# A change to a kernel

A Trainium2 kernel in raw Bass for eight cores. Each change is traced through the code before it is run; then its result is given, and at the end why.

## The inputs

From the reference program:

~~~python
kernel_name = 'mk_recurrent_d1_jaxref_1024_4e6351'
~~~

The reference program's inputs, by name, type and shape, before any split over the cores:

~~~text
L0_attn_x: float32 [2, 8192, 1024]
L0_attn_Wq: float32 [1024, 1024]
L0_attn_bq: float32 [1024]
L0_attn_Wk: float32 [1024, 1024]
L0_attn_bk: float32 [1024]
L0_attn_Wv: float32 [1024, 1024]
L0_attn_bv: float32 [1024]
L0_attn_Wo: float32 [1024, 1024]
L0_attn_bo: float32 [1024]
L0_ffn_W_fc: float32 [4096, 1024]
L0_ffn_ln_w: float32 [4096]
L0_ffn_ln_b: float32 [4096]
L0_ffn_W_proj: float32 [1024, 4096]
~~~

## The kernel

This version passes the check below. Parts that the changes do not touch are left out, as marked.

~~~python
import numpy as np
from contextlib import ExitStack
import ml_dtypes
import concourse.bass as bass
import concourse.mybir as mybir
F32 = mybir.dt.float32
BF16 = mybir.dt.bfloat16
AF = mybir.ActivationFunctionType
ALU = mybir.AluOpType
AXX = mybir.AxisListType.X
D = 1024
HP = 8
FF = 4096
HCN = FF // 128
SEQ = 8192
NG = SEQ // 512
# ... lines 17 to 19 left out
def build():
    nc = bass.Bass("TRN2", target_bir_lowering=False)
    def inp(name, shape, dt=F32):
        return nc.dram_tensor(name, shape, dt, kind="ExternalInput").ap()
    x_kv = inp("x_kv", [SEQ, D])
    Wq_p = inp("Wq_p", [D, D])
    Wk_p = inp("Wk_p", [D, D])
    Wv = inp("Wv", [D, D])
    Wo = inp("Wo", [D, D])
    bq_c = inp("bq_c", [128, 8])
    bk_c = inp("bk_c", [128, 8])
    bv_c = inp("bv_c", [128, 8])
# ... lines 32 to 34 left out
    lnw_i = inp("lnw", [128, HCN])
    lnb_i = inp("lnb", [128, HCN])
    tabk = inp("tabk", [NG, 128, 4096], BF16)
    tabq = inp("tabq", [4, 128, 4096], BF16)
    ind_i = inp("ind", [128, 1024], BF16)
    mask_i = inp("mask", [128, 512], BF16)
    y = nc.dram_tensor("y", [OWN, D], F32, kind="ExternalOutput").ap()
    K_dram = nc.dram_tensor("K_dram", [HP, 128, SEQ], BF16).ap()
    V_dram = nc.dram_tensor("V_dram", [HP, 128, 64 * 192], BF16).ap()
# ... lines 44 to 49 left out
    S = nc.alloc_semaphore
# ... lines 51 to 54 left out
    masks = sb("masks", [128, 512], BF16)
    bqc = sb("bqc", [128, 8])
    bkc = sb("bkc", [128, 8])
    bvc = sb("bvc", [128, 8])
    lnwc = sb("lnwc", [128, HCN])
    lnbc = sb("lnbc", [128, HCN])
    uacc = sb("uacc", [16, 4])
    udiag = sb("udiag", [16, 16])
    bias8 = sb("bias8", [128, 8])
    gsum = sb("gsum", [128, 64])
    gs2 = sb("gs2", [128, 2])
    thr = sb("thr", [128, 4])
    Q_sb = sb("Q_sb", [128, HP * OWN], BF16)
    psS = [es.enter_context(nc.psum_tensor(f"psS{i}", [128, 1024], F32)) for i in range(2)]
    pb = [es.enter_context(nc.psum_tensor(f"pb{i}", [128, 512], F32)) for i in range(4)]
# ... lines 70 to 91 stand in the diff
    rst = [sbA(f"rst{i}", [128, 4]) for i in range(2)]
    esA.close()
    esW = ExitStack()
    acc1 = esW.enter_context(nc.sbuf_tensor("acc1", [128, D], F32))
    acc0 = esW.enter_context(nc.sbuf_tensor("acc0", [128, D], F32))
    zb = [esW.enter_context(nc.sbuf_tensor(f"zb{i}", [128, D], F32)) for i in range(3)]
    wo_sb = esW.enter_context(nc.sbuf_tensor("wo_sb", [128, 8 * D], BF16))
    esB = ExitStack()
    sbB = lambda name, shape, dt=F32: esB.enter_context(nc.sbuf_tensor(name, shape, dt))
    xn5 = sbB("xn5", [128, 4 * 4096], BF16)
    wfc = [sbB(f"wfc{i}", [128, D], BF16) for i in range(3)]
    zst = [sbB(f"zst{i}", [128, 512]) for i in range(4)]
    wfb = [sbB(f"wfb{i}", [128, D]) for i in range(3)]
# ... lines 105 to 118 left out
    t1 = [sbD(f"t1{i}", [128, 512]) for i in range(2)]
    hsq = [sbD(f"hsq{i}", [128, D], BF16) for i in range(2)]
    hs = sbD("hs", [128, D])
    hs1 = sbD("hs1", [128, 256])
    hq1 = sbD("hq1", [128, 512])
    xf = [sbD(f"xf{i}", [128, D]) for i in range(2)]
    out = [sbD(f"out{i}", [128, D]) for i in range(2)]
    meanc = sbD("meanc", [128, 16])
    negmu = sbD("negmu", [128, 16])
    varc = sbD("varc", [128, 16])
    rstdc = sbD("rstdc", [128, 16])
    bob = sbD("bob", [128, D])
    esD.close()
# ... lines 132 to 137 stand in the diff
    q_x = [S(f"q_x{i}") for i in range(4)]
    s_bst = S("bn_stats_done")
    s_mv = S("mean_var_done")
    s_lnv = S("ln_of_var")
    s_rst = S("rstd_done")
    s_xn = S("x_normed")
    s_tr = S("x_transposed")
    s_xev = S("xnT_copied")
    s_xo = S("own_xnT_kept")
    q_xn = S("q_xn")
    q_tab = [S("q_tab0"), S("q_tab1")]
    s_k = S("qk_projected")
    s_kev = S("qk_copied")
    s_m = S("rope_products")
    s_rope = S("rotated")
    s_sq = S("squared")
    s_ind = S("norms_summed")
    s_uk = S("k_norms_maxed")
    s_uq = S("q_norms_maxed")
    q_ko = [S("q_ko0"), S("q_ko1")]
    s_v = S("v_projected")
    s_vev = S("v_copied")
    q_vo = [S("q_vo0"), S("q_vo1")]
    q_g = [S("q_g0"), S("q_g1")]
    s_gabs = S("gabs_summed")
    s_gd = S("gamma_dve")
    s_gp = S("gamma_pe")
    s_bd = S("bound_dve")
# ... lines 166 to 206 left out
    KU = lambda g, p: 4 * g + 4 * (g // 4) + p
    QU = lambda s, p: 20 * s + 16 + p
    NU = 80
    NST = [16 * s + 10 for s in range(4)]
    UNITS = [(q, s) for q in range(8) for s in range(4)]
    G0 = [0]
    for q, s in UNITS:
        G0.append(G0[-1] + NST[s])
    NSTEP = G0[-1]
# ... lines 216 to 227 left out
    for G in range(NSTEP):
        u, k = STEPS[G][0], G - G0[STEPS[G][0]]
        at = G + 2 if u == 0 else max(G + 2, G0[u] + 4 + k // 2)
        AV1[at].append(G)
        AV2[at + 1].append(G)
    NB = 4 * HCN
# ... lines 234 to 236 left out
    for G in range(NSTEP):
        k, n = G - G0[STEPS[G][0]], FILL[-1]
        if G < hold or k < 2 or 4 <= k < 7 or len(STEPS[G][3]) == 2:
            more = 0
        elif k < 4:
            more = 2 * k - 2
        else:
            more = 2 if n % 16 < 8 or n % 8 in (0, 3, 6) else 1
        more = min(more, 8 - n % 8, 8 * (NB + 1) - n)
        FILL.append(n + more)
        if more and (n + more) % 8 == 0:
# ... lines 248 to 254 left out
    for u in range(31):
        at = max(at, G0[u + 1] + 2)
# ... lines 257 to 261 left out
    for G in range(NSTEP):
# ... lines 263 to 276 left out
        PREP[G] = todo.pop(0)
        if not todo:
            ends.append(G)
    assert len(ORDER) == 64 and not todo
    TILE_AT = [ORDER.index(j) for j in range(64)]
    FREE_AT = {G0[4 * q + 3] + min(16 * r + 15, NST[3] - 1): (q + 1, r) for q in range(7) for r in range(4)}
    tr_ps = [psS[0][:, 0:512].bitcast(BF16), psS[0][:, 512:1024].bitcast(BF16)]
    kA, kB = psS[1][:, 0:512], psS[1][:, 512:1024]
    v0, v1 = pb[0], pb[1]
    ku, qu = pb[2], pb[3]
    cA, cB = pb[0], pb[1]
    fps = [pb[2], pb[3]]
# ... lines 289 to 294 stand in the diff
        e.wait_ge(s_xo, NG)
        e.wait_ge(s_gabs, 64)
        e.wait_ge(s_uk, 2 * NG)
        e.wait_ge(s_bd, 4)
        e.wait_ge(s_gd, 3)
        e.wait_ge(q_ko[0], 16 * 32)
        e.wait_ge(q_ko[1], 16 * 32)
        e.wait_ge(q_vo[0], 16 * 8)
        e.wait_ge(q_vo[1], 16 * 8)
        e.wait_ge(q_xn, 16 * 4)
    def attn_over(e):
        e.wait_ge(s_pv, NSTEP)
# ... lines 307 to 316 left out
    def sync_program(e):
        def load_x(g, sub):
            if g:
                e.wait_ge(s_xn, 4 * (g - 1) + sub + 1)
            r0 = 512 * g + 128 * sub
            e.dma_start(out=xt[:, sub * D:(sub + 1) * D], in_=x_kv[r0:r0 + 128, :]).then_inc(q_x[sub], 16)
        def load_tab(t):
            s, r = divmod(t, 5)
            if t >= 2:
                e.wait_ge(s_rope, 4 * (t - 1))
            src = tabq[s] if r == 4 else tabk[4 * s + r]
            e.dma_start(out=tab[t % 2][:], in_=src).then_inc(q_tab[t % 2], 16)
        def store_k(g, p):
            n = 4 * g + p
# ... lines 331 to 349 stand in the diff
            if g + 2 < NG:
                load_x(g + 2, 0)
                load_x(g + 2, 1)
            store_k(g, 1)
            if g + 2 < NG:
                load_x(g + 2, 2)
                load_x(g + 2, 3)
            store_k(g, 2)
# ... lines 358 to 376 stand in the diff
            for n in BLOCKS_AT.get(G, []):
                hc, tt = divmod(n, 4)
                e.wait_ge(s_zc, n + 1)
                e.dma_start(out=z_dram[hc, :, tt * 512:(tt + 1) * 512], in_=zst[n % 4][:]).then_inc(q_z[n % 4], 16)
            if G in FREE_AT:
                e.wait_ge(s_pv, G + 1)
                load_kv(*FREE_AT[G])
        ffn1_over(e)
        prep_over(e)
        for i in range(8):
            e.dma_start(out=wpp[:].rearrange("p (c n) -> p c n", c=HCN)[:, 4 * i:4 * i + 4, :],
                        in_=wp_dram.rearrange("c p n -> p c n")[:, 4 * i:4 * i + 4, :]).then_inc(q_w2, 16)
# ... lines 389 to 400 left out
                load_xf(tc + 2)
        e.wait_ge(q_y[0], 16 * 8)
        e.wait_ge(q_y[1], 16 * 8)
    def gpsimd_program(e):
        e.memset(identb[:], 0.0).then_inc(s_const, 1)
        e.wait_ge(s_const, 1)
        e.affine_select(out=identb[:], in_=identb[:], compare_op=ALU.not_equal, fill=1.0, base=0,
                        pattern=[[-1, 128]], channel_multiplier=1)
        e.memset(epscol[:], LN_EPS)
        e.memset(uacc[:], 0.0).then_inc(s_const, 1)
        wv = lambda w: w.rearrange("(c p) n -> p c n", p=128)
        wsv = lambda w: w[:].rearrange("p (c n) -> p c n", c=8)
# ... lines 413 to 421 stand in the diff
            ms = e.memset(Vst[i][:].rearrange("p (c v) -> p c v", v=192)[:, :, 64:128], 1.0)
        ms.then_inc(s_const, 1)
        def load_g(j):
            if j >= 2:
                e.wait_ge(s_gabs, j - 1)
            src = WfT[j] if j < 32 else WpT[j - 32]
            e.dma_start(out=gt[j % 2][:], in_=src).then_inc(q_g[j % 2], 16)
        for g in range(NG):
            s, k = divmod(g, 4)
            e.wait_ge(s_xev, 4 * g + 1)
            if k == 0 and s >= 2:
                e.wait_ge(s_k, QU(s - 2, 3) + 1)
                e.wait_ge(q_xn, 16 * (s - 1))
            e.tensor_copy(out=xo[s % 2][:].rearrange("p (f t) -> p f t", f=8)[:, :, 128 * k:128 * (k + 1)],
                          in_=xnT[g % 2][:].rearrange("p (f t) -> p f t", f=8)[:, :, 0:128]).then_inc(s_xo, 1)
# ... lines 437 to 443 stand in the diff
            j = ORDER[n]
            src = WfT[j] if j < HCN else WpT[j - HCN]
            e.dma_start(out=wfb[n % 3][:], in_=src).then_inc(q_wf[n % 3], 16)
        e.memset(acc1[:], 0.0)
        e.memset(acc0[:], 0.0).then_inc(s_const, 1)
        load_w(0)
        load_w(1)
        load_w(2)
        for n in range(64):
            e.wait_ge(s_tern, n + 1)
            if n + 3 < 64:
                load_w(n + 3)
# ... lines 456 to 473 left out
    def tensor_program(e):
        e.wait_ge(s_const, 2)
        def transpose_x(g, sub):
            w = 4 * g + sub
            e.wait_ge(s_xn, w + 1)
            if w >= 2:
                e.wait_ge(s_xev, w - 1)
            for fc in range(8):
                tr = e.transpose(tr_ps[w % 2][:, fc * 128:(fc + 1) * 128], xnb[w % 2][:, fc * 128:(fc + 1) * 128],
                                 identb[:])
            tr.then_inc(s_tr, 1)
        def project_k(g, p):
            u = KU(g, p)
            if p == 0:
                e.wait_ge(s_xev, 4 * (g + 1))
            if g == 0:
                e.wait_ge(q_wk[p], 16)
            if u:
                e.wait_ge(s_kev, 2 * (u - 1) if p == 0 and g % 4 == 0 else 2 * u)
            for ab, bank in ((0, kA), (1, kB)):
                for fc in range(8):
                    c = fc * D + 256 * p + 128 * ab
                    mm = e.matmul(bank, Wk_sb[:, c:c + 128], xnT[g % 2][:, fc * 512:(fc + 1) * 512],
                                  start=(fc == 0), stop=(fc == 7))
            mm.then_inc(s_k, 1)
        def project_q(s, p):
            u = QU(s, p)
            banks = (kA, kB) if p % 2 == 0 else (v0[:], v1[:])
            if p == 0:
                e.wait_ge(s_xo, 4 * (s + 1))
# ... lines 504 to 510 stand in the diff
                for fc in range(8):
                    c = fc * D + 256 * p + 128 * ab
                    mm = e.matmul(banks[ab], Wq_sb[:, c:c + 128], xo[s % 2][:, fc * 512:(fc + 1) * 512],
                                  start=(fc == 0), stop=(fc == 7))
            mm.then_inc(s_k, 1)
        def project_v(g, sub):
            v = 4 * g + sub
            if v == 0:
                e.wait_ge(q_wv, 16)
            if v:
# ... lines 521 to 526 stand in the diff
                                  Wv_sb[:, fc * D + 512 * half:fc * D + 512 * (half + 1)],
                                  start=(fc == 0), stop=(fc == 7))
            mm.then_inc(s_v, 1)
        def norms(u, p, bank):
            e.wait_ge(s_sq, u + 1)
            e.matmul(bank[:], ind_s[:, 128 * p:128 * (p + 1)], sq[u % 2][:, 0:512], start=(p == 0), stop=False)
            e.matmul(bank[:], ind_s[:, 512 + 128 * p:512 + 128 * (p + 1)], sq[u % 2][:, 512:1024],
# ... lines 534 to 583 stand in the diff
                e.wait_ge(s_ex, G - 1)
            if parts[0][0] == 16 * s:
                e.wait_ge(q_kv[s], 32 * (q + 1))
            b = psS[G % 2]
            qc = q * OWN + s * 512
            for kc, a, o in parts:
                w = 512 - 128 * a
                e.matmul(b[:, o:o + w], Ksb[0:64, 128 * kc:128 * (kc + 1)], Q_sb[0:64, qc + 128 * a:qc + 512],
                         start=True, stop=True)
                mm = e.matmul(b[:, 512 + o:512 + o + w], Ksb[64:128, 128 * kc:128 * (kc + 1)],
                              Q_sb[64:128, qc + 128 * a:qc + 512], start=True, stop=True, tile_position=(64, 0))
            mm.then_inc(s_S, 1)
# ... lines 596 to 601 stand in the diff
                    e.wait_ge(s_ex, H + 1)
                if H == G0[u] and u:
                    e.wait_ge(s_ue, u)
            P = Pb[H % 5]
            first = H == G0[u] and not second
            for n, (kc, a, o) in enumerate(parts):
                last = H == G0[u + 1] - 1 and second and n == len(parts) - 1
                w = 512 - 128 * a
                wA, wB = Vsb[:, 192 * kc:192 * kc + 128], Vsb[:, 192 * kc + 64:192 * kc + 192]
                pA, pB = P[:, o:o + w], P[:, 512 + o:512 + o + w]
                oA, oB = cA[:, 128 * a:512], cB[:, 128 * a:512]
                if kind == 0:
                    e.matmul(oA, wA[0:64], pA[0:64], start=first, stop=last)
                    mm = e.matmul(oB, wB[64:128], pB[64:128], start=first, stop=last, tile_position=(64, 0))
                else:
                    e.matmul(oB, wB[0:64], pB[0:64], start=first, stop=last)
                    mm = e.matmul(oA, wA[64:128], pA[64:128], start=first, stop=last, tile_position=(64, 0))
            mm.then_inc(s_pv if second else s_r1, 1)
# ... lines 620 to 625 stand in the diff
                    e.wait_ge(s_tern, TILE_AT[hc] + 1)
                if n >= 2:
                    e.wait_ge(s_zc, n - 1)
            mm = e.matmul(fps[n % 2][:], wfc[hc % 3][0:64, fc * 128:(fc + 1) * 128],
                          xn5[0:64, tt * 4096 + fc * 512:tt * 4096 + (fc + 1) * 512], start=(fc == 0), stop=False)
            if fc == 7:
                mm.then_inc(s_fl, 1)
        def ffn_high(n, fc):
            hc, tt = divmod(n, 4)
            if fc == 0:
                e.wait_ge(s_fl, n + 1)
            mm = e.matmul(fps[n % 2][:], wfc[hc % 3][64:128, fc * 128:(fc + 1) * 128],
                          xn5[64:128, tt * 4096 + fc * 512:tt * 4096 + (fc + 1) * 512], start=False, stop=(fc == 7),
# ... lines 639 to 656 left out
        for G in range(NSTEP + 4):
# ... lines 658 to 663 left out
            for H in AV2[G]:
                weigh(H, G % 2, True)
            for H in AV1[G]:
                weigh(H, G % 2, False)
# ... lines 668 to 715 left out
        def stats(b):
            e.wait_ge(s_hr, 2 * (b + 1))
            if b == 0:
                e.wait_ge(s_ue, 32)
            else:
                e.wait_ge(s_sd, 4 * b)
            for t in range(2):
                c = 2 * b + t
                e.matmul(stp[:, c:c + 1], hs1[:, 128 * t:128 * (t + 1)], ones_f[:, 0:1], start=True, stop=True)
                e.matmul(stp[:, 16 + c:17 + c], hq1[:, 128 * t:128 * (t + 1)], ones_f[:, 0:1],
                         start=True, stop=False)
                mm = e.matmul(stp[:, 16 + c:17 + c], hq1[:, 256 + 128 * t:256 + 128 * (t + 1)], ones_f[:, 0:1],
                              start=False, stop=True)
            mm.then_inc(s_st, 1)
        out_proj(0)
        out_proj(1)
        for i in range(8):
# ... lines 733 to 736 left out
            if i == 6:
                stats(0)
# ... lines 739 to 748 left out
        for b in range(1, 8):
            for i in range(4):
                ffn_out(4 * b + i, list(range(8)))
                if i == 1:
                    stats(b)
# ... lines 754 to 757 left out
    def scalar_program(e):
        e.wait_ge(s_const, 2)
        def rstd(g):
            e.wait_ge(s_mv, 4 * (g + 1))
            if g:
                e.wait_ge(s_rst, g)
            if g >= 2:
                e.wait_ge(s_xn, 4 * (g - 1))
            e.activation(out=lnv[:], in_=mv[g % 2][:].rearrange("p (s k) -> p s k", k=2)[:, :, 1], func=AF.Ln,
                         bias=epscol[:]).then_inc(s_lnv, 1)
            e.wait_ge(s_lnv, g + 1)
            e.activation(out=rst[g % 2][:], in_=lnv[:], func=AF.Exp, scale=-0.5).then_inc(s_rst, 1)
        def copy_x(g, sub):
            w = 4 * g + sub
            e.wait_ge(s_tr, w + 1)
            if sub == 0 and g >= 2:
                e.wait_ge(s_xo, g - 1)
            e.copy(out=xnT[g % 2][:].rearrange("p (f t) -> p f t", f=8)[:, :, sub * 128:(sub + 1) * 128],
                   in_=tr_ps[w % 2].rearrange("p (f t) -> p f t", f=8)).then_inc(s_xev, 1)
        def copy_qk(u, p, banks, bias):
            e.wait_ge(s_k, u + 1)
            if u >= 2:
                e.wait_ge(s_m, u - 1)
            for ab in range(2):
                e.activation(out=kab[u % 2][:, 512 * ab:512 * (ab + 1)], in_=banks[ab], func=AF.Identity,
                             bias=bias[:, 2 * p + ab:2 * p + ab + 1]).then_inc(s_kev, 1)
        def copy_v(g, sub):
            v = 4 * g + sub
            e.wait_ge(s_v, v + 1)
            if sub == 0 and g >= 2:
                e.wait_ge(q_vo[g % 2], 16 * (g // 2))
            for half, bank in ((0, v0), (1, v1)):
                dst = Vst[g % 2][:].rearrange("p (q c k d) -> p q c k d", q=8, c=4, k=3)
                e.copy(out=dst[:, 4 * half:4 * half + 4, sub, 0:3:2, :],
                       in_=bank[:].rearrange("p (q k d) -> p q k d", q=4, k=2)).then_inc(s_vev, 1)
        def gabs(j):
            e.wait_ge(q_g[j % 2], 16 * (j // 2 + 1))
            if j:
                e.wait_ge(s_gabs, j)
            e.activation(out=gjunk[:], in_=gt[j % 2][:], func=AF.Abs, accum_out=gsum[:, j:j + 1]).then_inc(s_gabs, 1)
# ... lines 798 to 837 stand in the diff
            if G >= 5:
                e.wait_ge(s_pv, G - 4)
            e.activation(out=Pb[G % 5][:], in_=psS[G % 2][:], func=AF.Exp, scale=0.125,
                         bias=bias8[:, q:q + 1]).then_inc(s_ex, 1)
        def gelu(k):
            b, i = divmod(k, 8)
            h = hT[b % 2][:, 1024 * i:1024 * (i + 1)]
            e.wait_ge(q_zb[k % 3], 16 * (k // 3 + 1))
            if i == 0 and b >= 2:
                e.wait_ge(s_pj, 4 * (b - 1))
                e.wait_ge(s_ha, 8 * (b - 1))
            e.activation(out=h, in_=zb[k % 3][:], func=AF.Gelu).then_inc(s_gelu, 1)
            if k == 0:
# ... lines 851 to 872 left out
        for b in range(8):
            more = b + 1 < 8
            if more:
# ... lines 876 to 879 left out
            if more:
# ... lines 881 to 883 left out
            if more:
# ... lines 885 to 888 left out
    def vector_program(e):
        e.wait_ge(s_const, 2)
        def stats(g):
            for sub in range(4):
                w = 4 * g + sub
                e.wait_ge(q_x[sub], 16 * (g + 1))
                if w >= 4:
                    e.wait_ge(s_mv, w - 3)
                for hf in range(2):
                    e.bn_stats(out=bst[:, 12 * sub + 6 * hf:12 * sub + 6 * hf + 6],
                               in_=xt[:, sub * D + 512 * hf:sub * D + 512 * (hf + 1)]).then_inc(s_bst, 1)
            for sub in range(4):
                w = 4 * g + sub
                e.wait_ge(s_bst, 2 * w + 2)
                if sub == 0 and g >= 2:
                    e.wait_ge(s_rst, g - 1)
                e.bn_aggr(out=mv[g % 2][:, 2 * sub:2 * sub + 2],
                          in_=bst[:, 12 * sub:12 * sub + 12]).then_inc(s_mv, 1)
        def normalise(g, sub):
            w = 4 * g + sub
            e.wait_ge(s_rst, g + 1)
            if w >= 2:
                e.wait_ge(s_tr, w - 1)
            e.tensor_scalar(out=xnb[w % 2][:], in0=xt[:, sub * D:(sub + 1) * D], scalar1=mv[g % 2][:, 2 * sub:2 * sub + 1],
                            scalar2=rst[g % 2][:, sub:sub + 1], op0=ALU.subtract, op1=ALU.mult).then_inc(s_xn, 1)
        def rotate(u, p, t, dst):
            k = kab[u % 2]
            tp = tab[t % 2][:, 1024 * p:1024 * (p + 1)]
            if p == 0:
                e.wait_ge(q_tab[t % 2], 16 * (t // 2 + 1))
            e.wait_ge(s_kev, 2 * u + 2)
            if u:
                e.wait_ge(s_rope, u)
# ... lines 922 to 927 left out
            e.tensor_sub(dst, pa[:].rearrange("p (k t) -> p k t", k=2),
                         pbb[:].rearrange("p (k t) -> p k t", k=2)).then_inc(s_rope, 1)
            e.wait_ge(s_rope, u + 1)
            if u >= 2:
                e.wait_ge(s_ind, u - 1)
            e.tensor_mul(sq[u % 2][:].rearrange("p (k t) -> p k t", k=2), dst, dst).then_inc(s_sq, 1)
        def rotate_k(g, p):
            n = 4 * g + p
            if n >= 2:
                e.wait_ge(q_ko[n % 2], 16 * (n // 2))
            rotate(KU(g, p), p, g + g // 4, kr[n % 2][:].rearrange("p (k t) -> p k t", k=2))
        def rotate_q(s, p):
            rotate(QU(s, p), p, 5 * s + 4,
                   Q_sb[:].rearrange("p (k f t) -> p f k t", k=2, f=4)[:, p, :, s * 512:(s + 1) * 512])
        def max_k(g):
            e.wait_ge(s_ind, KU(g, 3) + 1)
            e.reduce_max(uacc[:, 2:3], ku[0:16, :], axis=AXX).then_inc(s_uk, 1)
            e.wait_ge(s_uk, 2 * g + 1)
            e.tensor_max(uacc[:, 0:1], uacc[:, 0:1], uacc[:, 2:3]).then_inc(s_uk, 1)
        def max_q(s):
            e.wait_ge(s_ind, QU(s, 3) + 1)
            e.reduce_max(uacc[:, 3:4], qu[0:16, :], axis=AXX).then_inc(s_uq, 1)
            e.wait_ge(s_uq, 2 * s + 1)
            e.tensor_max(uacc[:, 1:2], uacc[:, 1:2], uacc[:, 3:4]).then_inc(s_uq, 1)
# ... lines 952 to 963 stand in the diff
                normalise(g + 1, 1)
            rotate_k(g, 1)
            if more:
                normalise(g + 1, 2)
                normalise(g + 1, 3)
            rotate_k(g, 2)
            rotate_k(g, 3)
            if g % 4 == 3:
                s = g // 4
                rotate_q(s, 0)
# ... lines 974 to 980 stand in the diff
        e.wait_ge(s_bd, 1)
        e.tensor_scalar_mul(udiag[:], identb[0:16, 0:16], uacc[:, 2:3]).then_inc(s_bd, 1)
        e.wait_ge(s_gabs, 64)
        e.reduce_sum(gs2[:], gsum[:].rearrange("p (w j) -> p w j", w=2), axis=AXX).then_inc(s_gd, 1)
        e.wait_ge(s_bp, 1)
        e.reduce_max(bias8[:], pb[2][:, 0:16].rearrange("p (q h) -> p q h", h=2), axis=AXX).then_inc(s_bd, 1)
        e.wait_ge(s_gp, 1)
        e.tensor_scalar(out=thr[:, 0:2], in0=pb[3][:, 0:2], scalar1=0.5 / (D * FF), scalar2=0.5 * ABS_EPS,
                        op0=ALU.mult, op1=ALU.add).then_inc(s_gd, 1)
        e.wait_ge(s_gd, 2)
# ... lines 991 to 997 stand in the diff
            c = 2 * sum(o < HCN for o in ORDER[:n]) + 5 * sum(o >= HCN for o in ORDER[:n])
            if i == 0:
                e.wait_ge(q_wf[b], 16 * (n // 3 + 1))
                if n:
                    e.wait_ge(s_tern, n)
                e.tensor_scalar(out=ta[:], in0=wfb[b][:], scalar1=thr[:, w:w + 1], scalar2=None,
                                op0=ALU.is_gt).then_inc(s_tn, 1)
            elif i == 1:
                e.tensor_scalar(out=tb[:], in0=wfb[b][:], scalar1=thr[:, 2 + w:3 + w], scalar2=None,
                                op0=ALU.is_lt).then_inc(s_tn, 1)
            elif i == 2 and w == 0:
                e.wait_ge(s_tn, c + 2)
# ... lines 1010 to 1015 left out
            elif i == 3:
# ... lines 1017 to 1021 left out
                e.tensor_scalar_mul(wpo[hc % 2][:], ta[:], lnwc[:, hc:hc + 1]).then_inc(s_tn, 1)
            elif i == 4:
                e.wait_ge(s_tn, c + 3)
                e.scalar_tensor_tensor(out=acc0[:], in0=ta[:], scalar=lnbc[:, hc:hc + 1], in1=acc0[:],
# ... lines 1026 to 1029 left out
        def unit_copy(u):
            e.wait_ge(s_pv, G0[u + 1])
# ... lines 1032 to 1035 left out
        def unit_end(u, i):
# ... lines 1037 to 1052 left out
                e.wait_ge(s_nr, 12 * u + i - 2)
                e.tensor_mul(x[:, c], x[:, c], r[:, c]).then_inc(s_nr, 1)
            else:
                e.wait_ge(s_nr, 12 * u + i - 2)
                e.tensor_scalar_add(Q_sb[:, qc:qc + 128], x[:, c], bvc[:, q:q + 1]).then_inc(s_nr, 1)
        def ffn_copy(n):
            e.wait_ge(s_f, n + 1)
            if n >= 4:
                e.wait_ge(q_z[n % 4], 16 * (n // 4))
            e.tensor_copy(out=zst[n % 4][:], in_=fps[n % 2][:]).then_inc(s_zc, 1)
        def c_copy(i):
            a = (acc1, acc0)[i // 2]
            e.wait_ge(s_cp, i + 1)
# ... lines 1066 to 1071 stand in the diff
                unit_copy(u - 1)
            if DIAG[G]:
                kc, a, o = parts[-1]
                i, np2 = parts[0][0] % 4, len(parts)
                e.wait_ge(s_ex, G + 1)
                P = Pb[G % 5][:].rearrange("p (h t) -> p h t", h=2)
                if np2 == 1:
                    P = P[:, :, 0:128]
                    m = masks[:, 128 * i:128 * (i + 1)].rearrange("p (h t) -> p h t", h=1).broadcast_to([128, 2, 128])
                elif a == 3:
                    P = P.rearrange("p h (k t) -> p h k t", t=128)[:, :, 0:4:3, :]
                    m = masks[:, 128 * i:128 * (i + 1)].rearrange("p (h k t) -> p h k t", h=1, k=1
                                                                  ).broadcast_to([128, 2, 2, 128])
                else:
                    P = P.rearrange("p h (k t) -> p h k t", t=128)[:, :, 0:4:2, :]
                    m = masks[:, 128 * i:128 * (i + 2)].rearrange("p (h k t) -> p h k t", h=1, k=2
# ... lines 1088 to 1161 left out
        for b in range(8):
            more = b + 1 < 8
            if more:
# ... lines 1165 to 1169 left out
            if more:
# ... lines 1171 to 1174 left out
            if more:
# ... lines 1176 to 1181 left out
            if more:
# ... lines 1183 to 1192 left out
def kv_rows(m):
    rows = []
    for g in range(NG):
# ... lines 1196 to 1198 left out
def own_rows(m):
    return np.concatenate([np.arange((4 * g + m) * 128, (4 * g + m + 1) * 128) for g in range(NG)])
# ... lines 1201 to 1210 left out
def prep_core(inp, c):
# ... lines 1212 to 1225 left out
    return {
        "x_kv": np.ascontiguousarray(x[b][rows]),
        "Wq_p": np.ascontiguousarray(f("L0_attn_Wq")[:, perm]),
        "Wk_p": np.ascontiguousarray(f("L0_attn_Wk")[:, perm]),
        "Wv": f("L0_attn_Wv"),
        "Wo": f("L0_attn_Wo"),
        "bq_c": np.ascontiguousarray(f("L0_attn_bq")[perm].reshape(8, 128).T),
        "bk_c": np.ascontiguousarray(f("L0_attn_bk")[perm].reshape(8, 128).T),
        "bv_c": np.ascontiguousarray(f("L0_attn_bv").reshape(8, 128).T),
# ... lines 1235 to 1249 left out
def kernel(**inputs):
# ... lines 1251 to 1253 left out
    res = run_bass_kernel_spmd(nc, in_maps, core_ids=list(range(8)))
# ... lines 1255 to 1259 left out
~~~

## The check

Each version is built for the chip and then run in the instruction-level simulator with its race detector on. The run must end, and the outputs must be finite and agree with the reference within bounds. A version can fail by a data race, a semaphore race, a deadlock, NaN or inf, wrong values, a read of memory that it has not written, or a refusal by the build. The simulator fills memory that was never written with NaN and refuses most reads of bytes that still belong to an earlier tile.

## Change 1, to the kernel above

~~~diff
--- before.py
+++ after.py
@@ -70,22 +70,22 @@
     esA = ExitStack()
     sbA = lambda name, shape, dt=F32: esA.enter_context(nc.sbuf_tensor(name, shape, dt))
     ind_s = sbA("ind_s", [128, 1024], BF16)
+    sq = [sbA(f"sq{i}", [128, 1024], BF16) for i in range(2)]
+    kr = [sbA(f"kr{i}", [128, 1024], BF16) for i in range(2)]
+    kab = [sbA(f"kab{i}", [128, 1024], BF16) for i in range(2)]
+    Vst = [sbA(f"Vst{i}", [128, 8 * 4 * 192], BF16) for i in range(2)]
+    Wv_sb = sbA("Wv_sb", [128, 8 * D], BF16)
+    xnT = [sbA(f"xnT{i}", [128, 8 * 512], BF16) for i in range(2)]
+    Wq_sb = sbA("Wq_sb", [128, 8 * D], BF16)
+    xo = [sbA(f"xo{i}", [128, 8 * 512], BF16) for i in range(2)]
+    xt = sbA("xt", [128, 4 * D])
     Wk_sb = sbA("Wk_sb", [128, 8 * D], BF16)
-    Wv_sb = sbA("Wv_sb", [128, 8 * D], BF16)
-    Wq_sb = sbA("Wq_sb", [128, 8 * D], BF16)
-    xt = sbA("xt", [128, 4 * D])
+    gt = [sbA(f"gt{i}", [128, D]) for i in range(2)]
     xnb = [sbA(f"xnb{i}", [128, D], BF16) for i in range(2)]
-    xnT = [sbA(f"xnT{i}", [128, 8 * 512], BF16) for i in range(2)]
-    xo = [sbA(f"xo{i}", [128, 8 * 512], BF16) for i in range(2)]
-    tab = [sbA(f"tab{i}", [128, 4096], BF16) for i in range(2)]
-    kab = [sbA(f"kab{i}", [128, 1024], BF16) for i in range(2)]
+    gjunk = sbA("gjunk", [128, D], BF16)
     pa = sbA("pa", [128, 1024], BF16)
     pbb = sbA("pbb", [128, 1024], BF16)
-    kr = [sbA(f"kr{i}", [128, 1024], BF16) for i in range(2)]
-    sq = [sbA(f"sq{i}", [128, 1024], BF16) for i in range(2)]
-    Vst = [sbA(f"Vst{i}", [128, 8 * 4 * 192], BF16) for i in range(2)]
-    gt = [sbA(f"gt{i}", [128, D]) for i in range(2)]
-    gjunk = sbA("gjunk", [128, D], BF16)
+    tab = [sbA(f"tab{i}", [128, 4096], BF16) for i in range(2)]
     bst = sbA("bst", [128, 4 * 2 * 6])
     mv = [sbA(f"mv{i}", [128, 8]) for i in range(2)]
     lnv = sbA("lnv", [128, 4])
@@ -132,6 +132,7 @@
     esW.close()
     s_const = S("const_by_gpsimd")
     q_const = S("q_const")
+    q_c0 = S("q_const_of_projections")
     q_wk = [S(f"q_wk{i}") for i in range(4)]
     q_wv = S("q_wv")
     q_wq = S("q_wq")
@@ -289,6 +290,7 @@
     ops = [pb[2][:], pb[3][:], psS[0][:, 0:512], psS[0][:, 512:1024]]
     stp, sqp = pb[0], pb[1][:, 0:512]
     wop = [psS[1][:, 0:512], psS[1][:, 512:1024]]
+    GABS = [range(0)] * 2 + [range(5 * (g - 2), min(5 * (g - 1), 64)) for g in range(2, NG)]
     def proj_over(e):
         e.wait_ge(s_ind, NU)
         e.wait_ge(s_vev, 8 * NG)
@@ -331,19 +333,19 @@
             e.wait_ge(s_rope, KU(g, p) + 1)
             e.dma_start(out=K_dram.rearrange("(r f) p c -> f p r c", f=4)[p][:, :, g * 512:(g + 1) * 512],
                         in_=kr[n % 2][:].rearrange("p (r c) -> p r c", r=2)).then_inc(q_ko[n % 2], 16)
+        def store_v(g):
+            e.wait_ge(s_vev, 8 * (g + 1))
+            e.dma_start(out=V_dram.rearrange("q p (c v) -> p q c v", v=192)[:, :, 4 * g:4 * g + 4, :],
+                        in_=Vst[g % 2][:].rearrange("p (q c v) -> p q c v", q=8, c=4)).then_inc(q_vo[g % 2], 16)
         for sub in range(4):
             load_x(0, sub)
-        e.dma_start(out=bkc[:], in_=bk_c).then_inc(q_const, 16)
-        e.dma_start(out=bqc[:], in_=bq_c).then_inc(q_const, 16)
-        e.dma_start(out=ind_s[:], in_=ind_i).then_inc(q_const, 16)
+        e.dma_start(out=bkc[:], in_=bk_c).then_inc(q_c0, 16)
+        e.dma_start(out=bqc[:], in_=bq_c).then_inc(q_c0, 16)
         load_tab(0)
+        e.dma_start(out=ind_s[:], in_=ind_i).then_inc(q_c0, 16)
         for sub in range(4):
             load_x(1, sub)
         load_tab(1)
-        e.dma_start(out=bvc[:], in_=bv_c).then_inc(q_const, 16)
-        e.dma_start(out=lnwc[:], in_=lnw_i).then_inc(q_const, 16)
-        e.dma_start(out=lnbc[:], in_=lnb_i).then_inc(q_const, 16)
-        e.dma_start(out=masks[:], in_=mask_i).then_inc(q_const, 16)
         for g in range(NG):
             t = g + g // 4
             store_k(g, 0)
@@ -358,19 +360,36 @@
             store_k(g, 3)
             if t + 2 < 20:
                 load_tab(t + 2)
-            e.wait_ge(s_vev, 8 * (g + 1))
-            e.dma_start(out=V_dram.rearrange("q p (c v) -> p q c v", v=192)[:, :, 4 * g:4 * g + 4, :],
-                        in_=Vst[g % 2][:].rearrange("p (q c v) -> p q c v", q=8, c=4)).then_inc(q_vo[g % 2], 16)
+            if g == NG - 1:
+                break
+            if g == 2:
+                e.dma_start(out=bvc[:], in_=bv_c).then_inc(q_const, 16)
+                e.dma_start(out=lnwc[:], in_=lnw_i).then_inc(q_const, 16)
+                e.dma_start(out=lnbc[:], in_=lnb_i).then_inc(q_const, 16)
+                e.dma_start(out=masks[:], in_=mask_i).then_inc(q_const, 16)
+            if g == 1:
+                store_v(0)
+            if g:
+                store_v(g)
             if g % 4 == 3 and t + 3 < 20:
                 load_tab(t + 3)
-        proj_over(e)
         def load_kv(q, r):
             e.dma_start(out=Ksb[:, 2048 * r:2048 * (r + 1)],
                         in_=K_dram[q, :, 2048 * r:2048 * (r + 1)]).then_inc(q_kv[r], 16)
             e.dma_start(out=Vsb[:, 16 * 192 * r:16 * 192 * (r + 1)],
                         in_=V_dram[q, :, 16 * 192 * r:16 * 192 * (r + 1)]).then_inc(q_kv[r], 16)
+        e.wait_ge(s_xn, 4 * NG)
+        e.wait_ge(s_tr, 4 * NG)
+        e.wait_ge(s_k, KU(NG - 1, 3) + 1)
+        e.wait_ge(s_gabs, 64)
         for r in range(4):
+            if r == 3:
+                store_v(NG - 1)
+            for i in range(2):
+                e.wait_ge(q_ko[i], 16 * 8 * (r + 1))
+                e.wait_ge(q_vo[i], 16 * 2 * (r + 1))
             load_kv(0, r)
+        proj_over(e)
         for tt in range(4):
             e.dma_start(out=xn5[:, 4096 * tt:4096 * (tt + 1)], in_=xn_dram[tt]).then_inc(q_xt, 16)
         for G in range(NSTEP):
@@ -413,9 +432,7 @@
         for p in range(4):
             e.dma_start(out=wsv(Wk_sb)[:, :, 256 * p:256 * (p + 1)],
                         in_=wv(Wk_p)[:, :, 256 * p:256 * (p + 1)]).then_inc(q_wk[p], 16)
-            if p == 0:
-                e.dma_start(out=wsv(Wv_sb), in_=wv(Wv)).then_inc(q_wv, 16)
-        e.dma_start(out=wsv(Wq_sb), in_=wv(Wq_p)).then_inc(q_wq, 16)
+        e.dma_start(out=wsv(Wv_sb), in_=wv(Wv)).then_inc(q_wv, 16)
         e.memset(ones_f[:], 1.0)
         e.memset(ones_b[:], 1.0)
         for i in range(2):
@@ -437,7 +454,9 @@
             if k == 3:
                 e.wait_ge(s_xo, 4 * (s + 1))
                 e.dma_start(out=xn_dram[s], in_=xo[s % 2][:]).then_inc(q_xn, 16)
-            for j in range(4 * g, 4 * g + 4):
+            if g == 1:
+                e.dma_start(out=wsv(Wq_sb), in_=wv(Wq_p)).then_inc(q_wq, 16)
+            for j in GABS[g]:
                 load_g(j)
         proj_over(e)
         def load_w(n):
@@ -504,7 +523,7 @@
                 e.wait_ge(q_wq, 16)
                 e.wait_ge(s_kev, 2 * u)
             elif p == 1:
-                e.wait_ge(s_vev, 8 * (4 * s + 4))
+                e.wait_ge(s_vev, 8 * (4 * s + 4) if s < 3 else 8 * (NG - 1))
             else:
                 e.wait_ge(s_kev, 2 * (u - 1))
             for ab in range(2):
@@ -521,6 +540,8 @@
                 e.wait_ge(s_vev, 2 * v)
             if sub == 0 and g and g % 4 == 0:
                 e.wait_ge(s_kev, 2 * (QU(g // 4 - 1, 3) + 1))
+            if sub == 0 and g == NG - 1:
+                e.wait_ge(s_kev, 2 * (QU(3, 3) + 1))
             for fc in range(8):
                 for half, bank in ((0, v0), (1, v1)):
                     mm = e.matmul(bank[:], xnT[g % 2][:, fc * 512 + sub * 128:fc * 512 + (sub + 1) * 128],
@@ -534,50 +555,83 @@
                      start=False, stop=(p == 3)).then_inc(s_ind, 1)
         for sub in range(4):
             transpose_x(0, sub)
-        e.wait_ge(q_const, 16 * 7)
-        for g in range(NG):
-            more = g + 1 < NG
+        for p in range(4):
+            project_k(0, p)
+            if p == 1:
+                e.wait_ge(q_c0, 16 * 3)
+            if p:
+                norms(KU(0, p - 1), p - 1, ku)
+        for sub in range(4):
+            transpose_x(1, sub)
+        norms(KU(0, 3), 3, ku)
+        for p in range(4):
+            project_k(1, p)
+            if p == 1:
+                e.wait_ge(s_uk, 2)
+            if p:
+                norms(KU(1, p - 1), p - 1, ku)
+        for sub in range(4):
+            project_v(0, sub)
+        for sub in range(4):
+            transpose_x(2, sub)
+            project_v(1, sub)
+        for g in range(2, NG - 1):
             project_k(g, 0)
+            if g % 4 == 0:
+                norms(QU(g // 4 - 1, 2), 2, qu)
             project_v(g, 0)
-            if g and g % 4 != 0:
-                norms(KU(g - 1, 3), 3, ku)
+            norms(*((QU(g // 4 - 1, 3), 3, qu) if g % 4 == 0 else (KU(g - 1, 3), 3, ku)))
             project_k(g, 1)
-            if more:
-                transpose_x(g + 1, 0)
+            transpose_x(g + 1, 0)
             project_v(g, 1)
-            if g:
-                e.wait_ge(s_uk, 2 * g)
+            e.wait_ge(s_uk, 2 * g)
             norms(KU(g, 0), 0, ku)
-            if more:
-                transpose_x(g + 1, 1)
+            transpose_x(g + 1, 1)
             project_k(g, 2)
             norms(KU(g, 1), 1, ku)
-            if more:
-                transpose_x(g + 1, 2)
+            transpose_x(g + 1, 2)
             project_v(g, 2)
-            if more:
-                transpose_x(g + 1, 3)
+            transpose_x(g + 1, 3)
             project_k(g, 3)
             norms(KU(g, 2), 2, ku)
             project_v(g, 3)
             if g % 4 == 3:
                 s = g // 4
-                if s:
-                    e.wait_ge(s_uq, 2 * s)
                 project_q(s, 0)
                 norms(KU(g, 3), 3, ku)
                 project_q(s, 1)
+                project_q(s, 2)
+                if s:
+                    e.wait_ge(s_uq, 2 * s)
                 norms(QU(s, 0), 0, qu)
-                project_q(s, 2)
+                project_q(s, 3)
                 norms(QU(s, 1), 1, qu)
-                project_q(s, 3)
-                norms(QU(s, 2), 2, qu)
-                norms(QU(s, 3), 3, qu)
+        g = NG - 1
+        for p in range(4):
+            project_k(g, p)
+            if p == 1:
+                e.wait_ge(s_uk, 2 * g)
+            norms(*((KU(g, p - 1), p - 1, ku) if p else (KU(g - 1, 3), 3, ku)))
+        project_q(3, 0)
+        norms(KU(g, 3), 3, ku)
+        project_q(3, 1)
+        project_q(3, 2)
+        e.wait_ge(s_uq, 6)
+        norms(QU(3, 0), 0, qu)
+        project_q(3, 3)
+        norms(QU(3, 1), 1, qu)
+        project_v(g, 0)
+        norms(QU(3, 2), 2, qu)
+        project_v(g, 1)
+        norms(QU(3, 3), 3, qu)
+        project_v(g, 2)
         e.wait_ge(s_bd, 2)
         e.matmul(pb[2][:, 0:16], ones_f[0:16, :], udiag[:], start=True, stop=True).then_inc(s_bp, 1)
         e.wait_ge(s_gd, 1)
         e.matmul(pb[3][:, 0:2], ones_f[:], gs2[:], start=True, stop=True).then_inc(s_gp, 1)
-        proj_over(e)
+        project_v(g, 3)
+        e.wait_ge(s_xev, 4 * NG)
+        e.wait_ge(s_kev, 2 * NU)
         def scores(G):
             u, q, s, parts = STEPS[G]
             if G >= 2:
@@ -596,6 +650,8 @@
         def weigh(H, kind, second):
             u, q, s, parts = STEPS[H]
             if not second:
+                if H == 0:
+                    e.wait_ge(s_vev, 8 * NG)
                 if DIAG[H]:
                     e.wait_ge(s_mask, NDIAG[H + 1])
                 else:
@@ -620,6 +676,9 @@
         def ffn_low(n, fc):
             hc, tt = divmod(n, 4)
             if fc == 0:
+                if n == 0:
+                    e.wait_ge(s_bd, 4)
+                    e.wait_ge(s_gd, 3)
                 if hc == 0:
                     e.wait_ge(q_xt, 16 * 4)
                 if tt == 0:
@@ -798,40 +857,62 @@
         rstd(0)
         for sub in range(4):
             copy_x(0, sub)
-        e.wait_ge(q_const, 16 * 7)
+        e.wait_ge(q_c0, 16 * 3)
         e.wait_ge(s_const, 3)
-        for g in range(NG):
-            more = g + 1 < NG
+        copy_qk(KU(0, 0), 0, (kA, kB), bkc)
+        rstd(1)
+        for p in range(1, 4):
+            copy_qk(KU(0, p), p, (kA, kB), bkc)
+        for sub in range(4):
+            copy_x(1, sub)
+        copy_qk(KU(1, 0), 0, (kA, kB), bkc)
+        rstd(2)
+        for p in range(1, 4):
+            copy_qk(KU(1, p), p, (kA, kB), bkc)
+        for sub in range(4):
+            copy_v(0, sub)
+        for sub in range(4):
+            copy_x(2, sub)
+            copy_v(1, sub)
+        for g in range(2, NG - 1):
+            js = list(GABS[g])
             copy_qk(KU(g, 0), 0, (kA, kB), bkc)
-            if more:
-                rstd(g + 1)
+            rstd(g + 1)
             copy_v(g, 0)
-            gabs(4 * g)
+            gabs(js[0])
             copy_qk(KU(g, 1), 1, (kA, kB), bkc)
-            if more:
-                copy_x(g + 1, 0)
+            copy_x(g + 1, 0)
             copy_v(g, 1)
-            if more:
-                copy_x(g + 1, 1)
-            gabs(4 * g + 1)
+            copy_x(g + 1, 1)
+            gabs(js[1])
             copy_qk(KU(g, 2), 2, (kA, kB), bkc)
-            if more:
-                copy_x(g + 1, 2)
+            copy_x(g + 1, 2)
             copy_v(g, 2)
-            if more:
-                copy_x(g + 1, 3)
-            gabs(4 * g + 2)
+            copy_x(g + 1, 3)
+            gabs(js[2])
             copy_qk(KU(g, 3), 3, (kA, kB), bkc)
             copy_v(g, 3)
-            gabs(4 * g + 3)
+            for j in js[3:]:
+                gabs(j)
             if g % 4 == 3:
                 for p in range(4):
                     copy_qk(QU(g // 4, p), p, (kA, kB) if p % 2 == 0 else (v0[:], v1[:]), bqc)
+        g = NG - 1
+        for p in range(4):
+            copy_qk(KU(g, p), p, (kA, kB), bkc)
+        for p in range(4):
+            copy_qk(QU(3, p), p, (kA, kB) if p % 2 == 0 else (v0[:], v1[:]), bqc)
+        for sub in range(3):
+            copy_v(g, sub)
         e.wait_ge(s_bd, 3)
         e.activation(out=bias8[:], in_=bias8[:], func=AF.Ln).then_inc(s_ba, 1)
         e.wait_ge(s_ba, 1)
         e.activation(out=bias8[:], in_=bias8[:], func=AF.Exp, scale=0.5).then_inc(s_ba, 1)
-        proj_over(e)
+        copy_v(NG - 1, 3)
+        e.wait_ge(s_tr, 4 * NG)
+        e.wait_ge(s_gabs, 64)
+        e.wait_ge(s_rope, NU)
+        e.wait_ge(s_bd, 4)
         for G in range(NSTEP):
             q = STEPS[G][1]
             e.wait_ge(s_S, G + 1)
@@ -952,12 +1033,33 @@
         stats(0)
         for sub in range(4):
             normalise(0, sub)
-        for g in range(NG):
+        stats(1)
+        rotate_k(0, 0)
+        rotate_k(0, 1)
+        normalise(1, 0)
+        normalise(1, 1)
+        rotate_k(0, 2)
+        normalise(1, 2)
+        normalise(1, 3)
+        rotate_k(0, 3)
+        stats(2)
+        rotate_k(1, 0)
+        max_k(0)
+        rotate_k(1, 1)
+        rotate_k(1, 2)
+        normalise(2, 0)
+        normalise(2, 1)
+        rotate_k(1, 3)
+        normalise(2, 2)
+        normalise(2, 3)
+        for g in range(2, NG):
             more = g + 1 < NG
             if more:
                 stats(g + 1)
             rotate_k(g, 0)
-            if g and g % 4 != 0:
+            if g % 4 == 0:
+                max_q(g // 4 - 1)
+            else:
                 max_k(g - 1)
             if more:
                 normalise(g + 1, 0)
@@ -974,7 +1076,7 @@
                 max_k(g)
                 for p in range(1, 4):
                     rotate_q(s, p)
-                max_q(s)
+        max_q(3)
         e.wait_ge(s_uk, 2 * NG)
         e.wait_ge(s_uq, 8)
         e.tensor_mul(uacc[:, 2:3], uacc[:, 0:1], uacc[:, 1:2]).then_inc(s_bd, 1)
@@ -991,7 +1093,7 @@
         e.tensor_scalar_mul(thr[:, 2:4], thr[:, 0:2], -1.0).then_inc(s_gd, 1)
         e.wait_ge(s_ba, 2)
         e.tensor_scalar_mul(bias8[:], bias8[:], -0.125).then_inc(s_bd, 1)
-        proj_over(e)
+        e.wait_ge(q_const, 16 * 4)
         def ternary(n, i):
             j = ORDER[n]
             w, hc, b = j // HCN, j % HCN, n % 3
@@ -1066,6 +1168,8 @@
             e.tensor_copy(out=a[:, 512 * (i % 2):512 * (i % 2) + 512], in_=fps[i % 2][:]).then_inc(s_cc, 1)
         for G in range(NSTEP):
             u, q, s, parts = STEPS[G]
+            if G == G0[1]:
+                proj_over(e)
             for n in BLOCKS_AT.get(G, []):
                 ffn_copy(n)
             if u and G == G0[u] + 1:
~~~

### Trace

1. Hunks in order.
- The esA tiles are reordered, same set and sizes.
- A new semaphore `q_c0` is added.
- `GABS` is added.
- Sync: bkc, bqc and ind_s move to `q_c0`. bvc, lnwc, lnbc and masks load at g == 2. `store_v` is split out. K/V loads start before `proj_over`.
- GpSimd: Wq loads at g == 1, and gt loads follow `GABS`.
- Tensor: waits change in `project_q` and `project_v`. The first two groups and the last are peeled, and the Q norms come later. `proj_over` gives way to waits on s_xev and s_kev, with guards in `weigh` and `ffn_low`.
- Scalar and vector: matching peels. `proj_over` is replaced by narrower waits, and on vector it moves to `G == G0[1]`.

2. GABS counts. g=2 gives 0..4, g=8 gives 30..34, g=14 gives range(60, 64) with four items, and g=15 gives range(65, 64), which is empty. Scalar runs g=2..14 with js[0], js[1], js[2] and js[3:], so 64 calls match 64 loads. Could loads and calls block each other? load_g(4) waits s_gabs >= 3, met by gabs(2) in scalar's g=2. gabs(5) in scalar's g=3 needs GpSimd's g=3, which waits s_xev >= 13. That is copy_x(3,0), issued in scalar's g=2. No cycle.

3. Constants. `q_c0` gets three increments of 16, and both readers wait 48. `q_const` gets four, and vector waits 64 before `ternary`, the masks and bvc. Each wait is for the full total, so partial DMA counts cannot satisfy it. Other q_const waits in left-out lines are not visible.

4. Prologue, vector against tensor. normalise(1,0) has w=4 and needs s_tr >= 3, from the transposes of group 0. normalise(1,2) needs s_tr >= 5, transpose_x(1,0). That transpose sits behind norms(KU(0,2)), needing s_sq >= 3 from rotate_k(0,2), which vector issues earlier. transpose_x(1,2) needs s_xev >= 5, copy_x(1,0), after scalar's copy_qk(u=3), which needs s_m >= 2. norms(KU(0,3)) needs s_sq >= 4; rotate_k(0,3) follows normalise(1,3), which needs s_tr >= 6, transpose_x(1,1). All these come earlier in their queues.

5. Group 1. The wait s_uk >= 2 before norms(KU(1,0)) needs max_k(0), which needs s_ind >= 4, norms(KU(0,3)), already before project_k(1,0). rotate_k(1,2) has u=6 and needs s_ind >= 5, norms(KU(1,0)). normalise(2,2) needs s_tr >= 9: transpose_x(2,0), after project_v(0,3). Those wait on copy_v(0,*), after copy_qk(u=7), needing s_m >= 6. It moves.

6. Sync in the prologue. store_k(0,1) sits behind load_x(2,0) and load_x(2,1), s_xn >= 5 and 6; rotate_k(0,3) needs q_ko[1] >= 16, and vector has both normalises before it. rotate_k(1,3), n=7, needs store n=5, behind s_xn >= 10; normalise(2,1) precedes it. copy_v(2,0) needs q_vo[0] >= 16, from store_v(0) at the end of sync's g=1, behind store_k(1,3) and load_tab(3) with s_rope >= 8; neither depends on copy_v(2,0).

7. xnT reuse. Does copy_x(2,*) overwrite xnT[0] while project_v(0,*), now late, still reads it? copy_x(2,0) waits s_tr >= 9, whose transpose is issued after project_v(0,3). The Trainium skill's tensor engine page states that MATMULs start and complete in program order, so the reads are over. GpSimd's read is covered by s_xo >= 1. xnT[1] follows the same pattern: transpose_x(3,0) comes after project_v(1,3).

8. Middle trip, g=4. project_k(4,0) has u=20 and waits s_kev >= 38, the copy of QU(0,2), the last user of kA. norms(QU(0,2)) gives s_ind 19, exactly what rotate_k(4,0) needs for sq. project_v(4,0) waits s_kev >= 40, the copy of QU(0,3) from v0/v1; norms(QU(0,3)) then gives 20 for max_q(0), placed after rotate_k(4,0). s_ind still rises in unit order. At g=7 the qu restart waits s_uq >= 2, met at g=4.

9. Last group. project_k(15,p) are units 72..75, Q units 76..79. project_q(3,1) writes v0/v1 after s_vev >= 120, that is, V through group 14. Then project_v(15,0) waits s_kev >= 160, the copy of unit 79, which needs s_m >= 78 from rotate_q(3,1), which needs s_ind >= 76: norms(KU(15,3)), issued earlier. rotate_q(3,3) needs s_ind >= 78, norms(QU(3,1)), also ahead of project_v(15,0). copy_v(15,0) needs q_vo[1] >= 112: odd groups 1 to 13, seven stores.

10. Bound computation. Tensor's pb[2] write waits s_bd >= 2, past max_k and max_q. Scalar waits s_bd >= 3 only after copy_v(15,2), and tensor has given s_bp before project_v(15,3). That last one waits s_vev >= 126, already counted. No cycle, and pb[0..1] against pb[2..3] are separate banks.

11. PSUM handover. Scores overwrite psS[0] and psS[1]: s_xev >= 64 and s_kev >= 160 cover the copies. `weigh` at H == 0 waits s_vev >= 128 before cA/cB. `ffn_low` at n == 0 waits s_bd >= 4 and s_gd >= 3 before pb[2] and pb[3]. Q_sb is complete, since norms(QU(3,3)) waited s_sq >= 80, which follows s_rope.

12. Early K/V loads, DRAM side. Part r reads groups 4r..4r+3: K stores n up to 16r+15, eight per q_ko, and two V stores per q_vo. Could a later store's partial increments meet the count? The DMA page warns of this for two in flight on one semaphore. rotate_k(n) waits q_ko >= 16*(n//2) before store n can issue, and copy_v does likewise on q_vo, so one is in flight per semaphore. store_v(15) is issued before r=3 waits for it.

13. Early K/V loads, SBUF side. In KiB from esA's base: ind_s 0, sq 2, kr 6, kab 10, Vst 14, Wv 38, xnT 54, Wq 70, xo 86, xt 102, Wk 118, gt 134, xnb 142, gjunk 146, pa/pbb 148, tab 152. Over them: acc1/acc0 0-8, zb 8-20, wo_sb 20-36, xn5 36-68, wfc 68-74, zst 74-82, wfb 82-94. The declarations of ta, tb, wpo, Ksb, Vsb and Pb are left out, so their places cannot be proved. The new waits name exactly xt (s_xn), Wk (s_k >= 76), gt (s_gabs) and xnb (s_tr). 16 KiB of K plus 24 KiB of V is 40 KiB, the extent of xt through gt. Scalar's waits s_tr, s_gabs and s_rope >= 80 name xnb, gjunk, pa and pbb, 10 KiB, which is five 2 KiB Pb tiles.

14. Other overlay writers before vector's `proj_over`. `ternary` first waits q_wf, loaded by GpSimd after its own `proj_over`. zst is written after s_f, which follows ffn_low's q_xt wait, loaded by sync after `proj_over`. unit_copy(0) runs at G0[1]+1, after vector's `proj_over`. In-place masks follow s_ex.

15. Weighing. No cycle, bank conflict or count mismatch was found. The riskiest new access is load_kv(0,0) into the overlay, closed by `e.wait_ge(s_xn, 4 * NG)`, `e.wait_ge(s_k, KU(NG - 1, 3) + 1)` and `e.wait_ge(s_gabs, 64)`, provided the unseen tiles lie over xt, Wk and gt as the sizes suggest. A pass is expected; a data race there is the remaining risk.

Verdict before the run: it passes the check (chance of passing: 82 in 100).

### Result

The version passed the check.

## Why change 1 passed

A near version deadlocked:

~~~text
DeadlockException: Deadlock detected!
simulate(): machine quiescent with 5 timeline(s) still parked — deadlock:
  Core 0: DVE waits for SP, SP waits for ACT, ACT waits for PE, PE waits for DVE.
  Core 0: DVE is stuck at I-24023 (EventSemaphore, just before kernel.py:1000): q_ko0 (Sem132) is 32 and must be >= 48. SP I-84 (DMACopy, kernel.py:334) would add 16, but comes 3 instructions after I-81, where SP is stuck; 29 more instructions would add to it.
[cut]
~~~

From that version to this one:

~~~diff
--- before.py
+++ after.py
@@ -368,5 +368,8 @@
                 e.dma_start(out=lnbc[:], in_=lnb_i).then_inc(q_const, 16)
                 e.dma_start(out=masks[:], in_=mask_i).then_inc(q_const, 16)
-            store_v(g)
+            if g == 1:
+                store_v(0)
+            if g:
+                store_v(g)
             if g % 4 == 3 and t + 3 < 20:
                 load_tab(t + 3)
~~~

The fragile place is where SP stores V of group 0. On PE, `project_v(0, sub)` now comes after all of group 1's `project_k` calls, so V of group 0 is ready late.

In the near version `store_v(g)` also ran at g = 0, so SP waited for `s_vev` >= 8 before `store_k(1, 0)`. The message shows DVE needing `q_ko0` >= 48 while it holds 32. `16 * (n // 2)` gives 48 at n = 6, that is `rotate_k(1, 2)`. The missing 16 is store n = 4, I-84, three instructions past I-81. I-81 is the `s_vev` wait: the message has SP waiting for ACT, `s_vev` is the only count from ACT that SP waits for there, and the V store, the `s_rope` wait and the K store follow it.

The rest likely runs so. ACT sits in `copy_v(0, 0)` for `s_v`. PE sits in `norms(KU(1, 2), 2, ku)` for `s_sq` >= 7, ahead of `project_v(0, 0)`. DVE gives that count only in `rotate_k(1, 2)`.

`if g == 1:` with `store_v(0)`, and `if g:`, move `store_v(0)` behind `store_k(1, 3)`, so n = 4 is stored first. The next K store, n = 8, is first needed by `rotate_k(2, 2)`. `copy_v(1, 3)` needs nothing from it.

The deciding rule comes from the code: a wait holds every later instruction of its queue.

The trace in hindsight. The forecast was right. Steps 4 to 6 decided it, by following the queues of PE, ACT, DVE and SP through groups 0 to 2. Step 6 puts `store_v(0)` behind `store_k(1,3)`, but tests it only against `copy_v(2,0)`. It checks `rotate_k(1,3)` with n = 7 and store n = 5, and skips `rotate_k(1,2)` with n = 6 and store n = 4, the edge that closed the near version's cycle. Step 13 rests on left-out declarations, as it says, and infers their places from sizes. The result settles its doubt about the early K/V loads for the simulator; a run on the chip is not run.

To carry over. When a producer is moved later on one engine, check every queue that waits for it in order: list what stands behind that wait, such as the K store here, and whether the producer's own engine needs it first.
